# A change to a kernel

A Trainium2 kernel in Tile for eight cores. Each change is traced through the code before it is run; then its result is given, and at the end why.

## The inputs

From the reference program:

~~~python
kernel_name = 'mk_xattn_ffn_d1_seqx_r8_160c64'
~~~

The reference program's inputs, by name, type and shape, before any split over the cores:

~~~text
x: bfloat16 [4, 256, 256]
ctx_1024: bfloat16 [4, 256, 128]
L0_xattn_Wq: bfloat16 [128, 128]
L0_xattn_bq: bfloat16 [128]
L0_xattn_Wk: bfloat16 [128, 128]
L0_xattn_bk: bfloat16 [128]
L0_ffn_gate_w: bfloat16 [8, 256]
L0_ffn_w_gate: bfloat16 [8, 128, 256]
L0_ffn_w_up: bfloat16 [8, 128, 256]
L0_ffn_w_down: bfloat16 [8, 256, 128]
L0_ffn_sh_gate: bfloat16 [256, 256]
L0_ffn_sh_up: bfloat16 [256, 256]
L0_ffn_sh_down: bfloat16 [256, 256]
L0_ffn_se_gate_w: bfloat16 [1, 256]
~~~

## The kernel

This version passes the check below.

~~~python
import ml_dtypes
import numpy as np
import concourse.bass as bass
import concourse.tile as tile
from concourse import mybir
from concourse.libnrt import PhysicalAddress, get_dma_mask_from_physical, logical_to_physical_core_id
F32 = mybir.dt.float32
BF16 = mybir.dt.bfloat16
FP16 = mybir.dt.float16
ALU = mybir.AluOpType
ACTF = mybir.ActivationFunctionType
AX = mybir.AxisListType
ENG = mybir.EngineType
EPS = 1e-5
N_RANKS = 8
R8 = ("core_a", "core_b", "hbm")
def input_shard_spec():
    return {
        "x": (("core_a", "core_b"), "hbm", None),
        "ctx_1024": (("core_a", "core_b"), None, None),
        "L0_ffn_w_gate": (R8, None, None),
        "L0_ffn_w_up": (R8, None, None),
        "L0_ffn_w_down": (R8, None, None),
        "L0_ffn_sh_gate": (R8, None),
        "L0_ffn_sh_up": (R8, None),
        "L0_ffn_sh_down": (R8, None),
    }
def rank_phys(arm, r):
    return logical_to_physical_core_id(arm.logical - arm.logical % 8 + r)
def kernel(tc, ins, outs):
    nc = tc.nc
    with (
        tc.sbuf_pool(name="sb", bufs=1) as sb,
        tc.psum_pool(name="ps", bufs=1) as psp,
        tc.manual_schedule(),
    ):
        body(tc, nc, sb, psp, ins, outs[0])
def split_bf16(v):
    hi = float(np.float32(v).astype(ml_dtypes.bfloat16))
    lo = float(np.float32(v - hi).astype(ml_dtypes.bfloat16))
    return hi, lo
def body(tc, nc, sb, psp, ins, out):
    def sbt(name, shape, dt=BF16):
        return sb.tile(shape, dt, name=name, tag=name)
    def pst(bank, shape, dt=F32):
        return psp.tile(shape, dt, name=f"ps{bank}", tag=f"ps{bank}")
    PE, V, A, G, S = nc.tensor, nc.vector, nc.scalar, nc.gpsimd, nc.sync
    mm = PE.matmul
    wq_sb = sbt("wq_sb", [128, 128])
    wk_sb = sbt("wk_sb", [128, 128])
    ctx_sb = sbt("ctx_sb", [128, 2, 128])
    x_sb = sbt("x_sb", [128, 256])
    wg_sb = sbt("wg_sb", [128, 256])
    wu_sb = sbt("wu_sb", [128, 256])
    wd_sb = sbt("wd_sb", [128, 2, 128])
    ws_sb = sbt("ws_sb", [96, 256])
    bq_sb = sbt("bq_sb", [128, 1])
    gw_sb = sbt("gw_sb", [9, 256])
    S.dma_start(out=wq_sb[:], in_=ins["L0_xattn_Wq"][:])
    S.dma_start(out=wk_sb[:], in_=ins["L0_xattn_Wk"][:])
    S.dma_start(out=wg_sb[:], in_=ins["L0_ffn_w_gate"][:].rearrange("e h c -> (e h) c"))
    S.dma_start(out=x_sb[:], in_=ins["x"][:].rearrange("b l d -> (b l) d"))
    S.dma_start(out=wu_sb[:], in_=ins["L0_ffn_w_up"][:].rearrange("e h c -> (e h) c"))
    S.dma_start(out=gw_sb[0:8, :], in_=ins["L0_ffn_gate_w"][:])
    S.dma_start(out=wd_sb[:], in_=ins["L0_ffn_w_down"][:].rearrange("e (j p) h -> p (e j) h", p=128))
    A.preload_act_table(ACTF.Exp)
    ident = sbt("ident", [128, 128])
    junk = sbt("junk", [128, 128])
    jmat = sbt("jmat", [128, 2, 258])
    mhalf = sbt("mhalf", [128, 1], F32)
    mask = sbt("mask", [128, 9], F32)
    epsc = sbt("epsc", [128, 2])
    e_hi, e_lo = split_bf16((256 * EPS) ** 0.5)
    V.memset(junk[:], 0.0)
    V.memset(ident[:], 0.0)
    V.memset(jmat[:], -1.0 / 256)
    V.memset(jmat[:, :, 256:257], 1.0 / 256)
    V.memset(mhalf[:], -0.5)
    V.memset(mask[:, 8:9], 1.0)
    V.memset(epsc[:, 0:1], e_hi)
    V.memset(epsc[:, 1:2], e_lo)
    G.dma_start(out=ctx_sb[:], in_=ins["ctx_1024"][:].rearrange("b (p j) c -> p (b j) c", j=2))
    G.dma_start(out=bq_sb[:], in_=ins["L0_xattn_bq"][:].unsqueeze(1))
    G.affine_select(
        out=ident[:], in_=ident[:], compare_op=ALU.not_equal, fill=1.0, base=0,
        pattern=[[-1, 128]], channel_multiplier=1,
    )
    G.dma_start(out=ws_sb[0:32, :], in_=ins["L0_ffn_sh_gate"][:])
    G.dma_start(out=ws_sb[32:64, :], in_=ins["L0_ffn_sh_up"][:])
    G.dma_start(out=ws_sb[64:96, :], in_=ins["L0_ffn_sh_down"][:])
    G.dma_start(out=gw_sb[8:9, :], in_=ins["L0_ffn_se_gate_w"][:])
    for k in range(2):
        G.affine_select(
            out=jmat[:, k, 0:256], in_=jmat[:, k, 0:256], compare_op=ALU.not_equal,
            fill=1.0 - 1.0 / 256, base=k, pattern=[[-1, 256]], channel_multiplier=2,
        )
    mg = sbt("mg", [128, 2, 128])
    mu = sbt("mu", [128, 2, 128])
    ms = sbt("ms", [128, 2, 96])
    md = sbt("md", [128, 2, 128])
    wgT = sbt("wgT", [128, 8, 2, 128])
    wuT = sbt("wuT", [128, 8, 2, 128])
    wsT = sbt("wsT", [128, 8, 2, 96])
    wdT = sbt("wdT", [128, 8, 2, 128])
    every = sbt("every", [128, N_RANKS, 256])
    mine = sbt("mine", [128, 256])
    def flat(t):
        return t[:].rearrange("p r a b -> p r (a b)")
    def odd_even(t, k):
        return t[:].rearrange("p (c j) -> p j c", j=2)[:, k, :]
    with tc.collective(
        replica_groups=[list(range(N_RANKS))],
        shared_outs=[wgT[:], wuT[:], wsT[:], wdT[:], every[:]], sems=5,
    ) as cc:
        s_g, s_u, s_s, s_d, s_y = cc.sems
        def share(dst, src, sem):
            inc = cc.remote_dma_broadcast_einops(
                flat(dst), src[:].rearrange("p a b -> p (a b)"), remote_sem=sem, repeat="R p f -> S p R f")
            cc.wait_inc(sem, inc, acquire=[dst[:]])
        ps_j = pst(5, [128, 128])
        def warm(n):
            for _ in range(n):
                mm(ps_j[:], junk[:], junk[:], start=True, stop=True)
        warm(21)
        ps_a = pst(1, [128, 128])
        mm(ps_a[:], wq_sb[:], wk_sb[:], start=True, stop=True)
        a_hi = sbt("a_hi", [128, 128])
        a_lo = sbt("a_lo", [128, 128])
        A.copy(out=a_hi[:], in_=ps_a[:])
        ctxT = sbt("ctxT", [128, 256])
        ps_ct = [pst(0, [128, 128], BF16), pst(6, [128, 128], BF16)]
        for k in range(2):
            PE.transpose(ps_ct[k][:], ctx_sb[:, k, :], ident[:])
        for k in range(2):
            A.copy(out=ctxT[:, 128 * k:128 * k + 128], in_=ps_ct[k][:])
        V.tensor_tensor(out=a_lo[:], in0=ps_a[:], in1=a_hi[:], op=ALU.subtract)
        st1 = sbt("st1", [128, 6], F32)
        mv1 = sbt("mv1", [128, 2], F32)
        ve1 = sbt("ve1", [128, 1], F32)
        rstd1 = sbt("rstd1", [128, 1], F32)
        V.bn_stats(out=st1[:], in_=x_sb[:])
        V.bn_aggr(out=mv1[:], in_=st1[:])
        V.tensor_scalar(out=ve1[:], in0=mv1[:, 1:2], scalar1=EPS, scalar2=None, op0=ALU.add)
        u_hi = sbt("u_hi", [128, 2, 128])
        u_lo = sbt("u_lo", [128, 2, 128])
        ps_u = [pst(2, [128, 128]), pst(3, [128, 128])]
        ps_w = pst(4, [128, 2, 128], BF16)
        for c in range(2):
            PE.transpose(ps_w[:, c, :], wg_sb[:, c * 128:(c + 1) * 128], ident[:])
        for k in range(2):
            mm(ps_u[k][:], wk_sb[:], bq_sb[:].to_broadcast([128, 128]), start=True, stop=False)
        A.copy(out=mg[:], in_=ps_w[:])
        share(wgT, mg, s_g)
        for k in range(2):
            mm(ps_u[k][:], a_hi[:], ctxT[:, 128 * k:128 * k + 128], start=False, stop=False)
            mm(ps_u[k][:], a_lo[:], ctxT[:, 128 * k:128 * k + 128], start=False, stop=True)
        for k in range(2):
            A.copy(out=u_hi[:, k, :], in_=ps_u[k][:])
        for k in range(2):
            V.tensor_tensor(out=u_lo[:, k, :], in0=ps_u[k][:], in1=u_hi[:, k, :], op=ALU.subtract)
        G.tensor_tensor(out=rstd1[:], in0=ve1[:], in1=mhalf[:], op=ALU.pow)
        ps_x = pst(6, [128, 2, 128], BF16)
        for k in range(2):
            PE.transpose(ps_x[:, k, :], odd_even(x_sb, k), ident[:])
        xT = sbt("xT", [128, 2, 128])
        V.tensor_copy(out=xT[:], in_=ps_x[:])
        ps_e = [pst(0, [128, 256]), pst(1, [128, 256])]
        ps_wu = pst(5, [128, 2, 128], BF16)
        def turn_up(c):
            PE.transpose(ps_wu[:, c, :], wu_sb[:, c * 128:(c + 1) * 128], ident[:])
        mm(ps_e[0][:], u_hi[:, 0, :], ctxT[:], start=True, stop=False)
        turn_up(0)
        mm(ps_e[0][:], u_lo[:, 0, :], ctxT[:], start=False, stop=True)
        turn_up(1)
        mm(ps_e[1][:], u_hi[:, 1, :], ctxT[:], start=True, stop=False)
        mm(ps_e[1][:], u_lo[:, 1, :], ctxT[:], start=False, stop=True)
        A.copy(out=mu[:], in_=ps_wu[:])
        share(wuT, mu, s_u)
        ps_wd = pst(4, [128, 2, 224], BF16)
        for c in range(2):
            PE.transpose(ps_wd[:, c, 128:224], ws_sb[:, c * 128:(c + 1) * 128], ident[0:96, 0:96])
        for j in range(2):
            PE.transpose(ps_wd[:, j, 0:128], wd_sb[:, j, :], ident[:])
        ps_g = pst(7, [128, 2, 16], BF16)
        for k in range(2):
            PE.transpose(ps_g[:, k, 0:9], odd_even(gw_sb, k), ident[0:9, 0:9])
        pe = sbt("pe", [128, 2, 256], FP16)
        pb = sbt("pb", [128, 2, 256], FP16)
        nmax = sbt("nmax", [128, 2], F32)
        ssum = sbt("ssum", [128, 2], F32)
        rsum = sbt("rsum", [128, 2], F32)
        for k in range(2):
            V.tensor_reduce(out=nmax[:, k:k + 1], in_=ps_e[k][:], axis=AX.X, op=ALU.max, negate=True)
        for k in range(2):
            A.activation(pe[:, k, :], ps_e[k][:], ACTF.Exp, bias=nmax[:, k:k + 1], accum_out=ssum[:, k:k + 1])
        A.preload_act_table(ACTF.Silu)
        xh = sbt("xh", [128, 256])
        gwT = sbt("gwT", [128, 2, 9])
        V.tensor_copy(out=ms[:], in_=ps_wd[:, :, 128:224])
        share(wsT, ms, s_s)
        V.tensor_scalar(out=xh[:], in0=x_sb[:], scalar1=mv1[:, 0:1], scalar2=rstd1[:], op0=ALU.subtract, op1=ALU.mult)
        ps_y = pst(6, [128, 258])
        for k in range(2):
            mm(ps_y[:, 256:257], ident[:], epsc[:, k:k + 1], start=k == 0, stop=k == 1)
        for m in range(2):
            mm(ps_y[:, 0:256], xT[:, m, :], jmat[:, m, 0:256], start=m == 0, stop=False)
        ps_xh = pst(5, [128, 2, 128], BF16)
        for k in range(2):
            PE.transpose(ps_xh[:, k, :], odd_even(xh, k), ident[:])
        ps_gc = pst(7, [128, 2, 9])
        ps_xt = [pst(0, [128, 128]), pst(1, [128, 128])]
        gw_hi = sbt("gw_hi", [128, 2, 9])
        gw_lo = sbt("gw_lo", [128, 2, 9])
        xhT = sbt("xhT", [128, 2, 128])
        def inverse(k):
            V.reciprocal(out=rsum[:, k:k + 1], in_=ssum[:, k:k + 1])
        def normalise(k):
            V.tensor_scalar(out=pb[:, k, :], in0=pe[:, k, :], scalar1=rsum[:, k:k + 1], scalar2=None, op0=ALU.mult)
        inverse(0)
        V.tensor_scalar(out=gwT[:], in0=ps_g[:, :, 0:9], scalar1=0.5, scalar2=None, op0=ALU.mult)
        for k in range(2):
            for m in range(2):
                mm(ps_gc[:, k, :], jmat[:, m, 0:256].rearrange("p (c j) -> p j c", j=2)[:, k, :], gwT[:, m, :], start=m == 0, stop=m == 1)
        for m in range(2):
            s = slice(128 * m, 128 * m + 128)
            for k in range(2):
                mm(ps_xt[m][:], jmat[:, k, s], xT[:, k, :], start=k == 0, stop=False)
        normalise(0)
        inverse(1)
        normalise(1)
        V.tensor_copy(out=gw_hi[:], in_=ps_gc[:])
        rstd1x2 = sbt("rstd1x2", [128, 1], F32)
        V.tensor_scalar(out=rstd1x2[:], in0=rstd1[:], scalar1=2.0, scalar2=None, op0=ALU.mult)
        V.tensor_tensor(out=gw_lo[:], in0=ps_gc[:], in1=gw_hi[:], op=ALU.subtract)
        V.tensor_copy(out=xhT[:], in_=ps_xh[:])
        ptc = sbt("ptc", [128, 2, 258])
        ps_p = [pst(2, [128, 258]), pst(3, [128, 258])]
        for n in range(2):
            mm(ps_p[n][:, 0:257], pb[:, 0, n * 128:(n + 1) * 128], jmat[:, 0, 0:257], start=True, stop=False)
        for n in range(2):
            mm(ps_p[n][:, 0:257], pb[:, 1, n * 128:(n + 1) * 128], jmat[:, 1, 0:257], start=False, stop=True)
        ps_g2 = pst(7, [128, 2, 2, 9])
        for n in range(2):
            for m in range(2):
                mm(ps_g2[:, 0, n, :], pb[:, m, n * 128:(n + 1) * 128], gw_hi[:, m, :], start=m == 0, stop=False)
                mm(ps_g2[:, 0, n, :], pb[:, m, n * 128:(n + 1) * 128], gw_lo[:, m, :], start=False, stop=m == 1)
        i = 0
        for n in range(2):
            for g in (gw_hi, gw_lo):
                mm(ps_g2[:, 1, 0, :], xT[:, n, :], g[:, n, :], start=i == 0, stop=i == 3)
                i += 1
        V.tensor_copy(out=ptc[:, 0, 0:257], in_=ps_p[0][:, 0:257])
        A.copy(out=ptc[:, 1, 0:128], in_=ps_p[1][:, 0:128])
        A.copy(out=ptc[:, 1, 128:257], in_=ps_p[1][:, 128:257])
        A.copy(out=md[:], in_=ps_wd[:, :, 0:128])
        share(wdT, md, s_d)
        rt_hi = sbt("rt_hi", [128, 2, 9])
        rt_lo = sbt("rt_lo", [128, 2, 9])
        s0 = sbt("s0", [128, 9], F32)
        s0x2 = sbt("s0x2", [128, 8], F32)
        V.tensor_copy(out=rt_hi[:], in_=ps_g2[:, 0])
        V.tensor_copy(out=s0[:], in_=ps_g2[:, 1, 0, :])
        V.tensor_tensor(out=rt_lo[:], in0=ps_g2[:, 0], in1=rt_hi[:], op=ALU.subtract)
        V.tensor_scalar(out=s0x2[:], in0=s0[:, 0:8], scalar1=2.0, scalar2=None, op0=ALU.mult)
        x1T = sbt("x1T", [128, 2, 128])
        for m in range(2):
            s = slice(128 * m, 128 * m + 128)
            for n in range(2):
                mm(ps_xt[m][:], ptc[:, n, s], xhT[:, n, :], start=False, stop=n == 1)
            (A.copy if m == 0 else V.tensor_copy)(out=x1T[:, m, :], in_=ps_xt[m][:])
            if m == 0:
                for n in range(2):
                    mm(ps_y[:, 0:256], xhT[:, n, :], ptc[:, n, 0:256], start=False, stop=n == 1)
        sq = sbt("sq", [128, 258])
        ve2 = sbt("ve2", [128, 1], F32)
        rstd2 = sbt("rstd2", [128, 1], F32)
        y_sb = sbt("y_sb", [128, 256])
        A.activation(sq[:, 0:257], ps_y[:, 0:257], ACTF.Square, scale=1.0 / 16, accum_out=ve2[:])
        G.tensor_tensor(out=rstd2[:], in0=ve2[:], in1=mhalf[:], op=ALU.pow)
        ps_s = pst(7, [128, 2, 9])
        i = 0
        for g in (rt_hi, rt_lo):
            for n in range(2):
                mm(ps_s[:, 0, :], xT[:, n, :], g[:, n, :], start=i == 0, stop=i == 3)
                i += 1
        for n in range(2):
            mm(ps_s[:, 1, 0:1], xhT[:, n, :], ptc[:, n, 256:257], start=n == 0, stop=n == 1)
        ps_o = [pst(5, [128, 128]), pst(4, [128, 128])]
        def project(dst, w, lo, hi):
            for c in range(2):
                mm(dst, x1T[:, c, :], w[:, lo:hi, c, :], start=c == 0, stop=c == 1)
        def project_shared(dst, lo):
            for c in range(2):
                mm(dst, x1T[:, c, :], wsT[:, :, c, lo:lo + 32], start=c == 0, stop=c == 1)
        sgl = sbt("sgl", [128, 10, 128])
        act = sbt("act", [128, 10, 128])
        actT = sbt("actT", [128, 10, 128])
        diag = sbt("diag", [128, 9, 128])
        def silu(e, src):
            A.activation(sgl[:, e:e + 2, :], src, ACTF.Silu, scale=rstd2[:])
        def gate(e, src):
            V.tensor_tensor(out=act[:, e:e + 2, :], in0=src, in1=sgl[:, e:e + 2, :], op=ALU.mult)
        def diag_g(e, n):
            G.affine_select(
                out=diag[:, e:e + n, :], in_=cu[:, e:e + n].unsqueeze(2).to_broadcast([128, n, 128]),
                compare_op=ALU.is_equal, fill=0.0, base=0, pattern=[[0, n], [-1, 128]], channel_multiplier=1,
            )
        def turn(e, dst):
            mm(dst, act[:, e, :], diag[:, min(e, 8), :], start=True, stop=True)
        def down(e, last=False):
            for h in range(2):
                rhs = wdT[:, e, h, :] if e < 8 else wsT[:, 4 * h:4 * h + 4, e - 8, 64:96]
                mm(ps_o[h][:], actT[:, e, :], rhs, start=h == 0 and e == 0, stop=last)
        def pair(t):
            return t[:].rearrange("p (a b) c -> p a (b c)", a=2)
        def gu(e, bg, bu):
            g, u = pst(bg, [128, 2, 128]), pst(bu, [128, 2, 128])
            project(g[:], wgT, e, e + 2)
            project(u[:], wuT, e, e + 2)
            return g, u
        g0, u0, g2, u2 = (pst(b, [128, 2, 128]) for b in (2, 3, 0, 1))
        def half(dst, w, e, c):
            mm(dst[:], x1T[:, c, :], w[:, e:e + 2, c, :], start=c == 0, stop=c == 1)
        half(g0, wgT, 0, 0)
        half(g2, wgT, 2, 0)
        half(g0, wgT, 0, 1)
        half(g2, wgT, 2, 1)
        for c in range(2):
            half(u0, wuT, 0, c)
        for c in range(2):
            half(u2, wuT, 2, c)
        sc = sbt("sc", [128, 9], F32)
        top = sbt("top", [128, 8], F32)
        sc2 = sbt("sc2", [128, 8], F32)
        mu2 = sbt("mu2", [128, 1], F32)
        mhr = sbt("mhr", [128, 9], F32)
        th = sbt("th", [128, 9], F32)
        cu = sbt("cu", [128, 9], F32)
        V.scalar_tensor_tensor(out=sc[:], in0=ps_s[:, 0, :], scalar=rstd1[:], in1=s0[:], op0=ALU.mult, op1=ALU.add)
        V.scalar_tensor_tensor(out=sc2[:], in0=ps_s[:, 0, 0:8], scalar=rstd1x2[:], in1=s0x2[:], op0=ALU.mult, op1=ALU.add)
        V.max(out=top[:], in_=sc[:, 0:8])
        V.tensor_tensor(out=mu2[:], in0=ps_s[:, 1, 0:1], in1=mv1[:, 0:1], op=ALU.add)
        V.scalar_tensor_tensor(
            out=sc[:, 0:8], in0=sc2[:], scalar=top[:, 0:1], in1=top[:, 1:2].to_broadcast([128, 8]),
            op0=ALU.subtract, op1=ALU.subtract)
        V.tensor_scalar(out=mask[:, 0:8], in0=sc2[:], scalar1=0.5, scalar2=top[:, 1:2], op0=ALU.mult, op1=ALU.is_ge)
        G.tensor_scalar(out=mhr[:], in0=mask[:], scalar1=rstd2[:], scalar2=0.5, op0=ALU.mult, op1=ALU.mult)
        V.tensor_scalar(out=y_sb[:], in0=ps_y[:, 0:256], scalar1=mu2[:], scalar2=None, op0=ALU.add)
        A.activation(th[:], sc[:], ACTF.Tanh, scale=rstd2[:])
        silu(0, g0[:])
        V.scalar_tensor_tensor(out=cu[:], in0=th[:], scalar=1.0, in1=mhr[:], op0=ALU.add, op1=ALU.mult)
        V.tensor_scalar(out=diag[:, 8, :], in0=ident[:], scalar1=cu[:, 8:9], scalar2=None, op0=ALU.mult)
        gate(0, u0[:])
        diag_g(0, 2)
        diag_g(2, 3)
        diag_g(5, 3)
        g4, u4 = pst(5, [128, 2, 128]), pst(7, [128, 2, 128])
        project(g4[:], wgT, 4, 6)
        project(u4[:], wuT, 4, 6)
        silu(2, g2[:])
        gate(2, u2[:])
        silu(4, g4[:])
        gs, us = pst(6, [128, 8, 32]), pst(0, [128, 8, 32])
        g6, u6 = pst(2, [128, 2, 128]), pst(1, [128, 2, 128])
        project_shared(gs[:], 0)
        mm(ps_o[1][:], ident[:], y_sb[:, 128:256], start=True, stop=False)
        project(g6[:], wgT, 6, 8)
        silu(8, pair(gs))
        gate(4, u4[:])
        t0 = pst(3, [128, 2, 128])
        turn(0, t0[:, 0, :])
        turn(1, t0[:, 1, :])
        project_shared(us[:], 32)
        project(u6[:], wuT, 6, 8)
        A.copy(out=actT[:, 0:2, :], in_=t0[:])
        silu(6, g6[:])
        gate(8, pair(us))
        t2 = pst(6, [128, 2, 128])
        turn(2, t2[:, 0, :])
        turn(3, t2[:, 1, :])
        gate(6, u6[:])
        t4 = pst(7, [128, 2, 128])
        turn(4, t4[:, 0, :])
        turn(5, t4[:, 1, :])
        A.copy(out=actT[:, 2:4, :], in_=t2[:])
        A.copy(out=actT[:, 4:6, :], in_=t4[:])
        for e in range(2):
            down(e)
        t8 = pst(0, [128, 2, 128])
        turn(8, t8[:, 0, :])
        turn(9, t8[:, 1, :])
        V.tensor_copy(out=actT[:, 8:10, :], in_=t8[:])
        for e in range(2, 4):
            down(e)
        t6 = pst(2, [128, 128])
        t7 = pst(3, [128, 128])
        turn(6, t6[:])
        turn(7, t7[:])
        A.copy(out=actT[:, 6, :], in_=t6[:])
        V.tensor_copy(out=actT[:, 7, :], in_=t7[:])
        for e in (4, 5, 8, 9, 6, 7):
            down(e, e == 7)
        V.tensor_tensor(out=mine[:, 0:128], in0=ps_o[0][:], in1=y_sb[:, 0:128], op=ALU.add)
        A.copy(out=mine[:, 128:256], in_=ps_o[1][:])
        loaded = (wq_sb, wk_sb, ctx_sb, x_sb, wg_sb, wu_sb, wd_sb, ws_sb, bq_sb, gw_sb, wgT, wuT, wsT, wdT)
        S.keepalive_nop([S.lower_ap(t[:]) for t in loaded])
        S.clobber_nop([S.lower_ap(t[64:96]) for t in (mg, mu, ms, md)])
        for t in (mg, mu, ms, md):
            G.memset(t[0:1, 0, 0:1], 0.0)
        out_v = out[:].rearrange("b l d -> (b l) d").rearrange("(r p) d -> p r d", p=128)
        for arm in tc.SwitchCoreId([ENG.Pool, ENG.SP], n=128):
            r = arm.logical % 8
            me = arm.pa.phys
            root = rank_phys(arm, 0)
            root_pa = PhysicalAddress.from_phys(root)
            if r != 0:
                cc.remote_dma(
                    every[:, r, :], mine[:], remote_sem=s_y, pid=root_pa.pnc, routing_id=root_pa.rid,
                    dma_engine_mask=get_dma_mask_from_physical(me, root),
                )
            else:
                nc.sync.dma_start(out=out_v[:, 0, :], in_=mine[:])
                S.keepalive_nop([S.lower_ap(wq_sb[:])])
                senders = range(1, N_RANKS)
                total = sum(bin(get_dma_mask_from_physical(rank_phys(arm, k), root)).count("1") for k in senders)
                cc.wait_inc(s_y, total, acquire=[every[:]])
                nc.sync.dma_start(out=out_v[:, 1:N_RANKS, :], in_=every[:, 1:N_RANKS, :])
~~~

## The check

Each version is built for the chip and then run in the instruction-level simulator with its race detector on. The run must end, and the outputs must be finite and agree with the reference within bounds. A version can fail by a data race, a semaphore race, a deadlock, NaN or inf, wrong values, a read of memory that it has not written, or a refusal by the build. The simulator fills memory that was never written with NaN and refuses most reads of bytes that still belong to an earlier tile. Tile gives a tile its slot at its first write; tiles of one tag take their slots in the order in which the code first writes them, while other ready work may be reordered; a deadlock over slots is found when the kernel is built.

## Change 1, to the kernel above

~~~diff
--- before.py
+++ after.py
@@ -12,6 +12,7 @@
 AX = mybir.AxisListType
 ENG = mybir.EngineType
 EPS = 1e-5
+SHRINK = (256 / 258) ** 0.5
 N_RANKS = 8
 R8 = ("core_a", "core_b", "hbm")
 def input_shard_spec():
@@ -69,16 +70,17 @@
     jmat = sbt("jmat", [128, 2, 258])
     mhalf = sbt("mhalf", [128, 1], F32)
     mask = sbt("mask", [128, 9], F32)
-    epsc = sbt("epsc", [128, 2])
-    e_hi, e_lo = split_bf16((256 * EPS) ** 0.5)
+    epsc = sbt("epsc", [128, 2, 2])
+    eps_parts = split_bf16((128 * EPS) ** 0.5)
     V.memset(junk[:], 0.0)
     V.memset(ident[:], 0.0)
     V.memset(jmat[:], -1.0 / 256)
     V.memset(jmat[:, :, 256:257], 1.0 / 256)
     V.memset(mhalf[:], -0.5)
     V.memset(mask[:, 8:9], 1.0)
-    V.memset(epsc[:, 0:1], e_hi)
-    V.memset(epsc[:, 1:2], e_lo)
+    for k in range(2):
+        for j in range(2):
+            V.memset(epsc[:, k, j:j + 1], eps_parts[k] * (1 - 2 * j))
     G.dma_start(out=ctx_sb[:], in_=ins["ctx_1024"][:].rearrange("b (p j) c -> p (b j) c", j=2))
     G.dma_start(out=bq_sb[:], in_=ins["L0_xattn_bq"][:].unsqueeze(1))
     G.affine_select(
@@ -193,15 +195,14 @@
             V.tensor_reduce(out=nmax[:, k:k + 1], in_=ps_e[k][:], axis=AX.X, op=ALU.max, negate=True)
         for k in range(2):
             A.activation(pe[:, k, :], ps_e[k][:], ACTF.Exp, bias=nmax[:, k:k + 1], accum_out=ssum[:, k:k + 1])
-        A.preload_act_table(ACTF.Silu)
         xh = sbt("xh", [128, 256])
         gwT = sbt("gwT", [128, 2, 9])
-        V.tensor_copy(out=ms[:], in_=ps_wd[:, :, 128:224])
+        A.copy(out=ms[:], in_=ps_wd[:, :, 128:224])
         share(wsT, ms, s_s)
         V.tensor_scalar(out=xh[:], in0=x_sb[:], scalar1=mv1[:, 0:1], scalar2=rstd1[:], op0=ALU.subtract, op1=ALU.mult)
         ps_y = pst(6, [128, 258])
         for k in range(2):
-            mm(ps_y[:, 256:257], ident[:], epsc[:, k:k + 1], start=k == 0, stop=k == 1)
+            mm(ps_y[:, 256:258], ident[:], epsc[:, k, :], start=k == 0, stop=k == 1)
         for m in range(2):
             mm(ps_y[:, 0:256], xT[:, m, :], jmat[:, m, 0:256], start=m == 0, stop=False)
         ps_xh = pst(5, [128, 2, 128], BF16)
@@ -216,8 +217,9 @@
             V.reciprocal(out=rsum[:, k:k + 1], in_=ssum[:, k:k + 1])
         def normalise(k):
             V.tensor_scalar(out=pb[:, k, :], in0=pe[:, k, :], scalar1=rsum[:, k:k + 1], scalar2=None, op0=ALU.mult)
+        rstd1x2 = sbt("rstd1x2", [128, 1], F32)
         inverse(0)
-        V.tensor_scalar(out=gwT[:], in0=ps_g[:, :, 0:9], scalar1=0.5, scalar2=None, op0=ALU.mult)
+        V.tensor_scalar(out=gwT[:], in0=ps_g[:, :, 0:9], scalar1=0.5 * SHRINK, scalar2=None, op0=ALU.mult)
         for k in range(2):
             for m in range(2):
                 mm(ps_gc[:, k, :], jmat[:, m, 0:256].rearrange("p (c j) -> p j c", j=2)[:, k, :], gwT[:, m, :], start=m == 0, stop=m == 1)
@@ -227,12 +229,13 @@
                 mm(ps_xt[m][:], jmat[:, k, s], xT[:, k, :], start=k == 0, stop=False)
         normalise(0)
         inverse(1)
+        V.tensor_scalar(out=rstd1x2[:], in0=rstd1[:], scalar1=2.0, scalar2=None, op0=ALU.mult)
         normalise(1)
         V.tensor_copy(out=gw_hi[:], in_=ps_gc[:])
-        rstd1x2 = sbt("rstd1x2", [128, 1], F32)
-        V.tensor_scalar(out=rstd1x2[:], in0=rstd1[:], scalar1=2.0, scalar2=None, op0=ALU.mult)
         V.tensor_tensor(out=gw_lo[:], in0=ps_gc[:], in1=gw_hi[:], op=ALU.subtract)
-        V.tensor_copy(out=xhT[:], in_=ps_xh[:])
+        A.copy(out=xhT[:], in_=ps_xh[:])
+        A.copy(out=md[:], in_=ps_wd[:, :, 0:128])
+        share(wdT, md, s_d)
         ptc = sbt("ptc", [128, 2, 258])
         ps_p = [pst(2, [128, 258]), pst(3, [128, 258])]
         for n in range(2):
@@ -249,11 +252,10 @@
             for g in (gw_hi, gw_lo):
                 mm(ps_g2[:, 1, 0, :], xT[:, n, :], g[:, n, :], start=i == 0, stop=i == 3)
                 i += 1
-        V.tensor_copy(out=ptc[:, 0, 0:257], in_=ps_p[0][:, 0:257])
-        A.copy(out=ptc[:, 1, 0:128], in_=ps_p[1][:, 0:128])
-        A.copy(out=ptc[:, 1, 128:257], in_=ps_p[1][:, 128:257])
-        A.copy(out=md[:], in_=ps_wd[:, :, 0:128])
-        share(wdT, md, s_d)
+        for lo, hi in ((0, 128), (128, 257)):
+            A.copy(out=ptc[:, 0, lo:hi], in_=ps_p[0][:, lo:hi])
+            V.tensor_copy(out=ptc[:, 1, lo:hi], in_=ps_p[1][:, lo:hi])
+        A.preload_act_table(ACTF.Silu)
         rt_hi = sbt("rt_hi", [128, 2, 9])
         rt_lo = sbt("rt_lo", [128, 2, 9])
         s0 = sbt("s0", [128, 9], F32)
@@ -263,28 +265,22 @@
         V.tensor_tensor(out=rt_lo[:], in0=ps_g2[:, 0], in1=rt_hi[:], op=ALU.subtract)
         V.tensor_scalar(out=s0x2[:], in0=s0[:, 0:8], scalar1=2.0, scalar2=None, op0=ALU.mult)
         x1T = sbt("x1T", [128, 2, 128])
-        for m in range(2):
-            s = slice(128 * m, 128 * m + 128)
-            for n in range(2):
-                mm(ps_xt[m][:], ptc[:, n, s], xhT[:, n, :], start=False, stop=n == 1)
-            (A.copy if m == 0 else V.tensor_copy)(out=x1T[:, m, :], in_=ps_xt[m][:])
-            if m == 0:
-                for n in range(2):
-                    mm(ps_y[:, 0:256], xhT[:, n, :], ptc[:, n, 0:256], start=False, stop=n == 1)
-        sq = sbt("sq", [128, 258])
-        ve2 = sbt("ve2", [128, 1], F32)
+        st2 = sbt("st2", [128, 6], F32)
+        mv2 = sbt("mv2", [128, 2], F32)
         rstd2 = sbt("rstd2", [128, 1], F32)
         y_sb = sbt("y_sb", [128, 256])
-        A.activation(sq[:, 0:257], ps_y[:, 0:257], ACTF.Square, scale=1.0 / 16, accum_out=ve2[:])
-        G.tensor_tensor(out=rstd2[:], in0=ve2[:], in1=mhalf[:], op=ALU.pow)
-        ps_s = pst(7, [128, 2, 9])
-        i = 0
-        for g in (rt_hi, rt_lo):
+        def attend_t(m):
             for n in range(2):
-                mm(ps_s[:, 0, :], xT[:, n, :], g[:, n, :], start=i == 0, stop=i == 3)
-                i += 1
-        for n in range(2):
-            mm(ps_s[:, 1, 0:1], xhT[:, n, :], ptc[:, n, 256:257], start=n == 0, stop=n == 1)
+                mm(ps_xt[m][:], ptc[:, n, 128 * m:128 * m + 128], xhT[:, n, :], start=False, stop=n == 1)
+        attend_t(0)
+        V.tensor_scalar(out=x1T[:, 0, :], in0=ps_xt[0][:], scalar1=SHRINK, scalar2=None, op0=ALU.mult)
+        for n in range(2):
+            mm(ps_y[:, 0:256], xhT[:, n, :], ptc[:, n, 0:256], start=False, stop=n == 1)
+        V.bn_stats(out=st2[:], in_=ps_y[:])
+        V.bn_aggr(out=mv2[:], in_=st2[:])
+        attend_t(1)
+        V.tensor_scalar(out=x1T[:, 1, :], in0=ps_xt[1][:], scalar1=SHRINK, scalar2=None, op0=ALU.mult)
+        G.tensor_tensor(out=rstd2[:], in0=mv2[:, 1:2], in1=mhalf[:], op=ALU.pow)
         ps_o = [pst(5, [128, 128]), pst(4, [128, 128])]
         def project(dst, w, lo, hi):
             for c in range(2):
@@ -323,6 +319,14 @@
             mm(dst[:], x1T[:, c, :], w[:, e:e + 2, c, :], start=c == 0, stop=c == 1)
         half(g0, wgT, 0, 0)
         half(g2, wgT, 2, 0)
+        ps_s = pst(7, [128, 2, 9])
+        i = 0
+        for g in (rt_hi, rt_lo):
+            for n in range(2):
+                mm(ps_s[:, 0, :], xT[:, n, :], g[:, n, :], start=i == 0, stop=i == 3)
+                i += 1
+        for n in range(2):
+            mm(ps_s[:, 1, 0:1], xhT[:, n, :], ptc[:, n, 256:257], start=n == 0, stop=n == 1)
         half(g0, wgT, 0, 1)
         half(g2, wgT, 2, 1)
         for c in range(2):
~~~

### Trace

1. The diff, in order.
 - Constant `SHRINK = (256 / 258) ** 0.5`.
 - `epsc` becomes [128, 2, 2], holding plus and minus halves of sqrt(128·EPS).
 - The Silu preload moves from after the Exp pair to after the `ptc` copies. The `ms` copy moves from V to A.
 - The eps matmul writes `ps_y[:, 256:258]`, bank 6.
 - `gwT` is scaled by `0.5 * SHRINK`. `rstd1x2` moves earlier on V.
 - `xhT` moves to A. `md` and `share(wdT, md, s_d)` move ahead of the `ps_p` matmuls.
 - The `ptc` copies are split: A reads bank 2, V reads bank 3.
 - The Square with accumulator becomes `bn_stats`/`bn_aggr` over 258 columns. `x1T` is scaled by SHRINK on V.
 - The `ps_s` matmuls, bank 7, move behind the first two `half` calls.

2. `epsc`: the loop writes (k,j) = (0,0), (0,1), (1,0), (1,1), that is hi, −hi, lo, −lo, so all four columns are written before PE reads them. `mm(ps_y[:, 256:258], ident[:], epsc[:, k, :], ...)` gives columns +e and −e with e² = 128·EPS. The next group, on columns 0:256, has start=True at m=0. The Trainium skill's PSUM page says such a start clears the bank's bits but not its data, and later matmuls touch only 0:256. Columns 256 and 257 therefore survive.

3. Is the variance over 258 columns right? The 256 data columns are centred by `jmat` (255/256 on the diagonal, −1/256 elsewhere, both exact in bf16), and +e and −e sum to zero. The sum of squares is 256·var + 256·EPS, and dividing by 258 gives (256/258)(var + EPS). So `rstd2` is the true inverse deviation times 1/SHRINK. A count of 258 fp32 is 1032 bytes, inside one bank, and every column has been written. `bn_stats` takes one PSUM input on V. `mv2[:, 1:2]` lies in SBUF, so the pow on G is legal.

4. Where must SHRINK appear? `silu` multiplies gate outputs by `rstd2`, and `x1T` carries SHRINK, so the product is right. The up projection carries SHRINK from `x1T`, and `mhr` supplies `rstd2`; that is right too. `y_sb = ps_y + mu2` uses neither. The Tanh scale is `rstd2` on `sc`, and `sc` carries SHRINK through `gwT`, column 8 included. The algebra closes at every use.

5. Bank reuse. Tag ps7 first writes run `ps_g`, `ps_gc`, `ps_g2`, `ps_s`, `u4`, `t4`; moving `ps_s` keeps that order. It waits for V's `rt_hi`, `s0` and `rt_lo` reads, which need only `ps_g2`. Tag ps0 runs `ps_xt[0]` then `g2`. The first `half(g2, wgT, 2, 0)` needs `x1T[:, 0, :]`, and V's read of `ps_xt[0]` produces it. While `g0` (bank 2) and `g2` (bank 0) are open, the starts of `ps_s` clear only bank 7. Both groups keep their partial sums.

6. Can the new order deadlock? On PE: attend_t(0), `ps_y`, attend_t(1), two halves, `ps_s`, the other halves. On V: the router splits, `x1T[0]`, `bn_stats`, `bn_aggr`, `x1T[1]`, later `sc`. The second half of g0 waits for `x1T[1]`, which waits for attend_t(1), issued earlier on PE. `sc` waits for `ps_s`, which waits for `rt_lo`, earlier on V. On A: `ms`, `xhT`, `md`, `ptc`. `xhT` needs transposes of `xh`, which V writes without needing A's later work. No cycle appears.

7. The shares. `md` is written by A before its share, and the order of shares stays g, u, s, d with one semaphore each. `ps_wd` is read by A for both `ms` and `md`, and `ps_o[1]` takes bank 4 only afterwards. The waits removed with the old position return at the new one, with `acquire=[dst[:]]` unchanged.

8. The `ptc` halves are 0:128 and 128:257 for both n, so column 256 used by the `mu2` matmul is written. Banks 2 and 3 differ, so A and V do not collide. Copies before the Silu preload are safe: the ScalarE page of the Trainium skill lists copy in every table set.

9. Does the scaled `gwT` keep its precision? `gwT = sbt("gwT", [128, 2, 9])` is bf16. `ps_g` is a bf16 transpose of a bf16 weight. Multiplying by 0.5 was exact; multiplying by 0.5·0.996116 is not. Take mantissa 1.25: the product 1.245145 falls between bf16 values 1.2421875 and 1.25, and it rounds to 1.2421875, a relative error of −0.0024. Mantissa 1.9375 gives 1.929975, rounding to 1.9296875, an error of −0.00015. The error varies with the weight, so it is not a common factor. `gw_hi` and `gw_lo` are split only after this rounding, from `ps_gc`, and cannot recover it.

10. What does that error reach? Every logit in `ps_g2` and `ps_s`, and so `top` and `mask`. With the common part removed, a spread near 0.001 of a logit's size remains. The other router terms are kept far finer: `a_lo`, `u_lo`, `gw_lo`, `rt_lo`, fp16 `pb`. The output view holds 8·128 = 1024 tokens. With eight roughly normal logits the gap between second and third has density near 2.6 per deviation, and a difference noise near 0.0012 gives about 0.0013 per token, so around one changed choice. A changed choice swaps an expert whose weight may approach one half. The bounds and the weights are not printed, so this stays an estimate.

11. Weighing: ordering, banks, tags and the variance identity close. The one open fault is the rounding of `gwT` in step 9, which leaves finite values but can select another expert for a token. The pass case rests on no token's margin falling inside that noise, or on bounds that absorb one such row. The forecast leans narrowly to wrong values.

Verdict before the run: it gives wrong values (chance of passing: 45 in 100).

### Result

The version passed the check.

## Why change 1 passed

A near version was refused by the build:

~~~text
AssertionError: tensor_scalar on nc.gpsimd: op0=add and op1=pow must each be one of bypass, add, subtract, mult, max, min, is_equal, is_gt, is_ge, is_le, is_lt, the Pool engine's TENSOR_SCALAR op set (neuron-cc: NCC_IXCG966 "Instruction engine check failed (Pool)"; a bit-vector op pair is a Vector-engine-only form there, NCC_IBIR766). not_equal and the bit-vector ops run on nc.vector.tensor_scalar; divide, pow, mod and abs_max on neither engine's tensor_scalar
~~~

From that version to this one (the hunks that bear on the fault; 2 others are left out):

~~~diff
--- before.py
+++ after.py
@@ -11,4 +13,5 @@
 ENG = mybir.EngineType
 EPS = 1e-5
+SHRINK = (256 / 258) ** 0.5
 N_RANKS = 8
 R8 = ("core_a", "core_b", "hbm")
@@ -64,4 +71,6 @@
     mhalf = sbt("mhalf", [128, 1], F32)
     mask = sbt("mask", [128, 9], F32)
+    epsc = sbt("epsc", [128, 2, 2])
+    eps_parts = split_bf16((128 * EPS) ** 0.5)
     V.memset(junk[:], 0.0)
     V.memset(ident[:], 0.0)
@@ -70,4 +79,7 @@
     V.memset(mhalf[:], -0.5)
     V.memset(mask[:, 8:9], 1.0)
+    for k in range(2):
+        for j in range(2):
+            V.memset(epsc[:, k, j:j + 1], eps_parts[k] * (1 - 2 * j))
     G.dma_start(out=ctx_sb[:], in_=ins["ctx_1024"][:].rearrange("b (p j) c -> p (b j) c", j=2))
     G.dma_start(out=bq_sb[:], in_=ins["L0_xattn_bq"][:].unsqueeze(1))
@@ -189,5 +201,7 @@
         share(wsT, ms, s_s)
         V.tensor_scalar(out=xh[:], in0=x_sb[:], scalar1=mv1[:, 0:1], scalar2=rstd1[:], op0=ALU.subtract, op1=ALU.mult)
-        ps_y = pst(6, [128, 256])
+        ps_y = pst(6, [128, 258])
+        for k in range(2):
+            mm(ps_y[:, 256:258], ident[:], epsc[:, k, :], start=k == 0, stop=k == 1)
         for m in range(2):
             mm(ps_y[:, 0:256], xT[:, m, :], jmat[:, m, 0:256], start=m == 0, stop=False)
@@ -206,5 +220,5 @@
         rstd1x2 = sbt("rstd1x2", [128, 1], F32)
         inverse(0)
-        V.tensor_scalar(out=gwT[:], in0=ps_g[:, :, 0:9], scalar1=0.5, scalar2=None, op0=ALU.mult)
+        V.tensor_scalar(out=gwT[:], in0=ps_g[:, :, 0:9], scalar1=0.5 * SHRINK, scalar2=None, op0=ALU.mult)
         for k in range(2):
             for m in range(2):
@@ -260,12 +274,12 @@
                 mm(ps_xt[m][:], ptc[:, n, 128 * m:128 * m + 128], xhT[:, n, :], start=False, stop=n == 1)
         attend_t(0)
-        V.tensor_copy(out=x1T[:, 0, :], in_=ps_xt[0][:])
-        for n in range(2):
-            mm(ps_y[:], xhT[:, n, :], ptc[:, n, 0:256], start=False, stop=n == 1)
+        V.tensor_scalar(out=x1T[:, 0, :], in0=ps_xt[0][:], scalar1=SHRINK, scalar2=None, op0=ALU.mult)
+        for n in range(2):
+            mm(ps_y[:, 0:256], xhT[:, n, :], ptc[:, n, 0:256], start=False, stop=n == 1)
         V.bn_stats(out=st2[:], in_=ps_y[:])
         V.bn_aggr(out=mv2[:], in_=st2[:])
         attend_t(1)
-        V.tensor_copy(out=x1T[:, 1, :], in_=ps_xt[1][:])
-        G.tensor_scalar(out=rstd2[:], in0=mv2[:, 1:2], scalar1=EPS, scalar2=-0.5, op0=ALU.add, op1=ALU.pow)
+        V.tensor_scalar(out=x1T[:, 1, :], in0=ps_xt[1][:], scalar1=SHRINK, scalar2=None, op0=ALU.mult)
+        G.tensor_tensor(out=rstd2[:], in0=mv2[:, 1:2], in1=mhalf[:], op=ALU.pow)
         ps_o = [pst(5, [128, 128]), pst(4, [128, 128])]
         def project(dst, w, lo, hi):
~~~

The easiest place to break was the second variance. `rstd2` must carry EPS, and Pool must form it with an operation it allows. The near version wrote `G.tensor_scalar(out=rstd2[:], in0=mv2[:, 1:2], scalar1=EPS, scalar2=-0.5, op0=ALU.add, op1=ALU.pow)`, and the build refused it: the message lists the ops allowed in Pool's `tensor_scalar`, and `pow` is not among them. That rule comes from the message.

This version keeps the power in `G.tensor_tensor(out=rstd2[:], in0=mv2[:, 1:2], in1=mhalf[:], op=ALU.pow)`, the form the passing kernel already builds. With no add left on Pool, EPS enters through `mm(ps_y[:, 256:258], ident[:], epsc[:, k, :], start=k == 0, stop=k == 1)`. The two columns hold plus and minus sqrt(128·EPS), so their sum is 0 and their squares add 256·EPS. `bn_stats` over 258 columns then gives (256/258)(var + EPS). SHRINK on `x1T` and `gwT` cancels the factor at each use of `rstd2`.

The columns survive the later start on 0:256 because, by the Trainium skill's PSUM page, a start clears written-bits of the bank and leaves data alone.

On a chip. No chip run of this version is shown, and a pass in the simulator leaves that open.

The trace in hindsight. The forecast in step 11 went wrong, and it rested on step 10's estimate. Step 9 holds, its arithmetic on `0.5 * SHRINK` included: bf16 `gwT` takes a weight-dependent rounding. Step 10 put it at "around one changed choice" by assuming normal logits and a guessed gap density, and called that an estimate. Step 11 made it the verdict by also supposing a bound too tight for one such row; none of these is printed. The run shows only that any difference stayed within the bounds, not whether a choice changed.

The printed code gave a reason for caution: the rounding touches only the router weights and the shared expert's gate weight (column 8 of `gwT`), while the direct paths are scaled in fp32 from PSUM before `x1T` is stored. The passing version still has this rounding. It changes precision and drops no term.

Steps 2 to 8 recount correctly. Step 3 called the pow on G legal only because `mv2` lies in SBUF; the op set also decides, as the near version's message shows. The form was already in the passing kernel.

To carry over. When an epsilon is folded into extra statistics columns, recount the sum, the squares and the divisor, follow the factor to every use, and check the engine's op set for the power. Treat an estimated bf16 routing flip as a risk, not as the verdict, when margins and bounds are not printed.
